# A change to a kernel

A Trainium2 kernel in raw Bass. Each change is traced through the code before it is run; then its result is given, and at the end why.

## The inputs

From the reference program:

~~~python
kernel_name = 'mk_recurrent_d2_jaxref_r8_d5fcc0'
~~~

The reference program's inputs, by name, type and shape:

~~~text
L0_attn_x: float32 [8, 256, 128]
L0_attn_W_in: float32 [256, 128]
L0_attn_W_conv: float32 [128, 1, 4]
L0_attn_b_conv: float32 [128]
L0_attn_W_xproj: float32 [32, 128]
L0_attn_W_dt: float32 [128, 128]
L0_attn_b_dt: float32 [128]
L0_attn_A_log: float32 [128, 16]
L0_attn_ln_gamma: float32 [128]
L0_attn_ln_beta: float32 [128]
L0_attn_W_out: float32 [128, 128]
L0_attn_b_out: float32 [128]
L0_ffn_Wr: float32 [128, 8]
L0_ffn_br: float32 [8]
L0_ffn_ln_g: float32 [128]
L0_ffn_ln_b: float32 [128]
L0_ffn_W1: float32 [8, 128, 512]
L0_ffn_b1: float32 [8, 512]
L0_ffn_W2: float32 [8, 512, 128]
L0_ffn_b2: float32 [8, 128]
L1_attn_in_proj_w: float32 [512, 128]
L1_attn_conv_w: float32 [256, 1, 4]
L1_attn_conv_b: float32 [256]
L1_attn_x_proj_w: float32 [192, 64]
L1_attn_dt_proj_w: float32 [256, 16]
L1_attn_dt_proj_b: float32 [256]
L1_attn_A_log: float32 [256, 16]
L1_attn_Dskip: float32 [256]
L1_attn_out_proj_w: float32 [128, 256]
L1_ffn_w_router: float32 [128, 8]
L1_ffn_w_gating: float32 [128, 8]
L1_ffn_w_gate: float32 [8, 128, 512]
L1_ffn_w_up: float32 [8, 128, 512]
L1_ffn_w_down: float32 [8, 512, 128]
~~~

## The kernel

This version passes the check below. Parts that the changes do not touch are left out, as marked.

~~~python
import concourse.bass as bass
from concourse import mybir
from contextlib import ExitStack
F32 = mybir.dt.float32
F32R = mybir.dt.float32r
ALU = mybir.AluOpType
ACT = mybir.ActivationFunctionType
AXX = mybir.AxisListType.X
B, L, D = 8, 256, 128
NB = 2
T = NB * L
PAIRS = B // NB
TT = T // 128
E, FT = 8, 4
UNITS = E * FT
N = 16
KC = 4
J1 = 2
C1 = J1 * N
Y_BANK, OUT_BANK, HID_BANK, DRIVE_BANK, UP_BANK, DX_BANK, HEAD_BANK = 0, 1, 2, 4, 5, 6, 7
RING = 4
SIX = 6
HIDS = 2
ROWS = 4
CWR = 2
LATE = 6
LAG1 = 3
RING_Y = 3
GATE_TEMP = 0.1
EPS = 1e-5
V0 = dict(conv=0, bconv=4, bdt=5, alog=6, gam=22, bet=23, lng=24, lnb=25)
V0_COLS = 26
V1 = dict(conv=0, bconv=8, bdt=10, alog=12, dskip=44)
V1_COLS = 46
NT = PAIRS * TT
BLOCK = 256
BLOCKS = (B * L - E) // BLOCK + E
PACK = dict(w1=FT * 128, w2=FT * D, b1=FT, b2=D)
PACK_COLS = sum(PACK.values())
ROUTE = dict(before=128, iota=NT * E, steps=E * E, blocks=BLOCKS * E, lane=1)
PE0 = {1: "xin", 9: "z", 13: "dt", 15: "row"}
# ... lines 42 to 54 stand in the diff
ACT1 = {5: "xn", 7: "xnT", 10: "lexp", 14: "row0", 15: "cwT", 19: "dt0", 21: "row1", 23: "dt1", 26: "ln", 29: "hand xr",
        30: "dec0"}
DVE1 = {1: "stat1", 2: "var1", 4: "xn", 9: "lmax", 11: "soft1", 12: "soft2", 13: "soft3", 21: "rest0", 24: "rest1",
        29: "del0", 30: "low"}
POOL1 = {2: "var1", 22: "less0", 25: "less1"}
XW_SLOT = 30
SPARED = 4
FIRST_GATES = [125, 127]
CH0 = [UNITS * i + (2 * c if i < PAIRS - 1 else int(1.5 * c)) for i in range(PAIRS) for c in range(N)]
CHUNKS1 = [c if c < 8 else c - 1 for c in range(C1)]
SCAN1 = [at + 1 for at in CHUNKS1]
DECAYS1 = [[c for c in range(2, C1) if FT * e + 3 <= SCAN1[c] <= FT * e + 6] for e in range(E)]
PLACE = [k % SIX for k in range(UNITS - FT)] + [0, 1, 4, 5]
SUM_LAG1 = 4
GROUP_OF = [2 if i in (1,) else 1 for i in range(PAIRS)]
GROUPS0 = [list(range(N * i + k, N * i + k + GROUP_OF[i])) for i in range(PAIRS) for k in range(0, N, GROUP_OF[i])]
GROUP0 = {g: n for n, group in enumerate(GROUPS0) for g in group}
SUM0_AT = [CH0[group[-1]] + (4 if len(group) > 1 else max(3, 5 - group[0] % N) if group[0] >= N else 3) for group in GROUPS0]
PRODS = 2
LAST_GROUPS = [list(range(k, k + 4)) for k in range(0, 28, 4)] + [[28, 29], [30], [31]]
LAST_OF = {c: n for n, group in enumerate(LAST_GROUPS) for c in group}
LAST_SUM_AT = [max(CHUNKS1[group[-1]] + (4 if len(group) > 1 else 3), LATE + 1) for group in LAST_GROUPS]
LAST_Y = [LAST_OF[N * m + N - 1] + 1 for m in range(J1)]
FINISH_Y0 = CHUNKS1[N - 1] + SUM_LAG1 + 1
DVE_TAIL = {36: "y", 39: "yn1 yn2", 42: "shift"}
PE_TAIL = {37: "y", 44: "yn", 46: "s"}
POOL_TAIL = {40: "yn2"}
ACT_TAIL = {43: "yn", 45: "ynT", 47: "s"}
DVE_TAIL_LAST = PE_TAIL_LAST = POOL_TAIL_LAST = ACT_TAIL_LAST = {}
FIRST_LATE = 10
DVE_LATE0 = {0: "y", 3: "yn1 yn2", 5: "shift", 7: "ynT", 9: "s gated"}
PE_LATE0 = {1: "y", 6: "yn", 8: "s"}
POOL_LATE0 = {4: "yn2", 9: "out"}
ACT_LATE0 = {5: "yn"}
BY_ACT = 2
SCATTER_AT = [k // 4 for k in range(NT)]
# ... lines 91 to 97 stand in the diff
GATHER_AT = [80, 88, 96, 115]
TANH_AT = [85, 93, 102, 120]
GATE_AT = [87, 95, 104, 122]
GATED_AT = [88, 96, 114]
AHEAD = 4
FIRST_DVE = 10
SUMMED_BY = [GROUP0[N * i + N - 1] + 1 for i in range(PAIRS)]
PRODUCT_OF = []
for group in GROUPS0:
    free = range(RING_Y if len(group) == 1 else RING_Y - 1)
    PRODUCT_OF.append(min(free, key=lambda k: max([n for n, at in enumerate(PRODUCT_OF) if at == k], default=-1)))
def added(n):
    return sum(1 for group in GROUPS0[:n + 1] if len(group) > 1)
def product_before(n, k):
    return max([m for m in range(n) if PRODUCT_OF[m] == k], default=-1) + 1
CB_RING = 6
CB_OF = [g % CB_RING if g < 9 * CB_RING else (0, 1, 2, 3, 5)[(g - 9 * CB_RING) % 5] for g in range(PAIRS * N)]
def cb_before(g):
    earlier = [n for n in range(min(g, PAIRS * N)) if CB_OF[n] == (CB_OF[g] if g < PAIRS * N else g - PAIRS * N)]
    return earlier[-1] if earlier else None
def cb_use(g):
    return CB_OF[:g + 1].count(CB_OF[g])
EARLY = dict(ident=128, vec0=V0_COLS, w_in0=2 * D, w_r0=E, w_dt0=D, w_row0=96, vec1=V1_COLS)
LATER = dict(w_out0=D, w_in1=2 * J1 * 128, w_r1=2 * E, w_row1=J1 * 96, w_out1=J1 * D)
SETUP_DVE = 16
def now(slots, u):
    if isinstance(slots, dict):
        return slots.get(u, "").split()
    return [c for c, at in enumerate(slots) if at == u]
def steps(slots):
    return " ".join(slots.values()).split()
def tile_of(step):
    digits = [c for c in step if c.isdigit()]
    return int(digits[0]) if digits else 0
def pair_tail(own, last, s):
    i, u = divmod(s, UNITS)
    found = [(i, name) for name in now(last, u)] if i == PAIRS - 1 else []
    return ([(i - 1, name) for name in now(own, u + UNITS)] if i > 0 else []) + found
BANK0 = "xin z dt row".split()
BANK1 = "xnT logits xi0 row0 cwT xi1 dt0 z0 row1 dt1 z1".split()
BANK10 = list(BANK_OF10)
def bank_order(j):
    return BANK10 if j == 0 else BANK1
STREAM = [item for e in range(E) for item in ([EXTRA[e]] if e in EXTRA else []) + list(range(FT * e, FT * e + FT))]
assert len(STREAM) % HIDS == 0
def stream_bank(item):
    return HID_BANK + STREAM.index(item) % HIDS
def stream_before(item, extras):
    items = [k for k in STREAM if extras or isinstance(k, int)]
    at, bank = STREAM.index(item), stream_bank(item)
    earlier = [k for k in items if stream_bank(k) == bank and STREAM.index(k) < at]
# ... lines 149 to 151 left out
def mixture_bank(i):
    return OUT_BANK if i == PAIRS - 1 else HEAD_BANK
# ... lines 154 to 167 left out
        self.sem, self.per0, self.per1, self.start = sem, per0, per1, start
    def at0(self, i, n):
        return i * self.per0 + n + self.start
    def at1(self, i, n):
        return i * self.per1 + n + self.start + PAIRS * self.per0
class Chain:
    def __init__(self, eng, sem):
        self.eng, self.sem, self.n = eng, sem, 0
# ... lines 176 to 179 left out
def build(nc, x, out, x1, crow, cwrow, sorted_in, sorted_out, w):
    ctx = ExitStack()
    with ctx:
        sb = lambda name, shape, dt=F32: ctx.enter_context(nc.sbuf_tensor(name, shape, dt))
# ... lines 184 to 189 left out
        bank = [ctx.enter_context(nc.psum_tensor(f"bank{k}", [128, 512], F32)) for k in range(8)]
# ... lines 191 to 212 left out
        xt, xn = sb("xt", [128, TT, D]), sb("xn", [128, TT, D])
        XNP = sb("XNP", [128, NB, KC - 1 + L])
        XNT = XNP[:, :, KC - 1:]
# ... lines 216 to 231 left out
        lg, lexp = sb("lg", [128, 2 * TT, E]), sb("lexp", [128, 2 * TT, E])
        lmax, lsum, linv = sb("lmax", [128, 2 * TT]), sb("lsum", [128, 2 * TT]), sb("linv", [128, 2 * TT])
        cw = sb("cw", [128, TT, E])
        cwT = sb("cwT", [E, T])
# ... lines 236 to 240 left out
        XH, XL, XR = sb("XH", [128, T], F32R), sb("XL", [128, T], F32R), sb("XR", [128, T])
# ... lines 242 to 244 left out
        fill, owner = sb("fill", [128, E, E]), sb("owner", [128, BLOCKS, E])
        slot_f, owner_f = sb("slot_f", [128, NT]), sb("owner_f", [128, BLOCKS])
        slot_of, rows_of = sb("slot_of", [128, NT], mybir.dt.int32), sb("rows_of", [128, BLOCKS], mybir.dt.int32)
        delta = sb("delta", [128, J1, T])
        dx = bank[DX_BANK][:, :]
        CB = sb("CB", [128, ROWS, 2, T])
        decay, state = sb("decay", [128, SIX, T]), sb("state", [128, RING, T])
        drive = bank[DRIVE_BANK][:, :]
# ... lines 253 to 258 left out
        x_cols = [xt[:, :, :].rearrange("p k d -> p (k d)"), xn[:, :, :].rearrange("p k d -> p (k d)"),
# ... lines 260 to 317 left out
        xh_ready, xl_ready, xr_ready = sig("xh_ready", 0, 1), sig("xl_ready", 0, 1), sig("xr_ready", 0, 1)
# ... lines 319 to 338 left out
        def tail_bank(i):
            return bank[Y_BANK if i == PAIRS - 1 else UP_BANK]
# ... lines 341 to 347 left out
        def by_batch(ap):
            return ap.rearrange("p (b l) -> p b l", b=NB)
# ... lines 350 to 357 left out
        def extra_bank(j, name):
            return bank[BANK_OF10[name] if first_pair(j) else stream_bank(name)][:, :]
        def head_bank(j, name):
            return bank[BANK_OF10[name] if first_pair(j) else HEAD_BANK]
        def first_pair(j):
            return isinstance(j, int) and j == 0
# ... lines 364 to 370 left out
        def _(sp):
            tokens = lambda ap, i: ap[i * T:i * T + T, :].rearrange("(k p) d -> p k d", p=128)
            def load_gate(e):
                if e >= 2:
                    sp.wait_ge(wl_ready.sem, wl_ready.at0(0, e - 1))
                if e == 0:
                    sp.wait_ge(cv_ready.sem, cv_ready.at0(0, 1))
                sp.dma_start(stage[:, e % 2, :], w["Wg"][e]).then_inc(stage_in[e].sem, 16)
# ... lines 379 to 386 left out
            def load_cb0(g):
# ... lines 388 to 391 left out
                src = crow[(g // N) % 2, 0, g % N:g % N + 1, :, :].rearrange("n k t -> n (k t)")
                sp.dma_start(cb_pair(g).rearrange("p k t -> p (k t)"), src.to_broadcast((128, 2 * T))).then_inc(cb0_in[CB_OF[g]].sem, 16)
            def load_cb1(j, c):
# ... lines 395 to 401 left out
                for h in range(2):
                    src = crow[j % 2, m, N * h + n:N * h + n + 1, :, :].rearrange("n k t -> n (k t)")
                    dst = CB[64 * h:64 * h + 64, c % ROWS, :, :].rearrange("p k t -> p (k t)")
                    sp.dma_start(dst, src.to_broadcast((64, 2 * T))).then_inc(cb_in[c % ROWS].sem, 16)
            def send_rows(j, layer, m):
                sp.wait_ge(*(use0(head_read, j, "row") if layer == 0 else use1(head_read, j, f"row{m}")))
                count = N if layer == 0 else 2 * N
                for k, at in enumerate((0, 64)):
                    sp.dma_start(crow[j % 2, m, 0:count, k, :], rows[at:at + count, m, :]).then_inc(rows_out[m].sem, 16)
            def load_block(b):
                if b == 0:
                    for k in range(TT):
                        sp.wait_ge(scattered[k].sem, scattered[k].at0(0, 16 * PAIRS))
                if b >= 2:
                    sp.wait_ge(blk_turned.sem, blk_turned.at0(0, b - 1))
                src = sorted_in[BLOCK * b:BLOCK * b + BLOCK, :].rearrange("(k p) d -> p k d", p=128)
                sp.dma_start(blk_x[:, b % 2, :, :], src).then_inc(blk_in[b % 2].sem, 16)
            def store_block(b):
                sp.wait_ge(blk_out_ready.sem, blk_out_ready.at0(0, b + 1))
                dst = sorted_out[BLOCK * b:BLOCK * b + BLOCK, :].rearrange("(k p) d -> p k d", p=128)
                sp.dma_start(dst, blk_out[:, b % 2, :, :]).then_inc(blk_out_done[b % 2].sem, 16)
            def load_cw(j, e):
                if j == 0 and e == 0:
                    sp.wait_ge(state_used.sem, state_used.at0(0, max(g for g in range(PAIRS * N) if CB_OF[g] == ROWS) + 1))
                if j > 0 or e >= CWR:
                    sp.wait_ge(xw_ready.sem, xw_ready.at1(j, e - CWR + 1))
                if e == 0:
                    sp.wait_ge(cw_out.sem, cw_out.at1(j, 16))
                src = cwrow[j % 2, e:e + 1, :].to_broadcast((128, T))
                sp.dma_start(cwb[:, e % CWR, :], src).then_inc(cw_in[e % CWR].sem, 16)
            def send_cw(j):
                sp.wait_ge(*use1(head_read, j, "cwT"))
                sp.dma_start(cwrow[j % 2, :, :], cwT[:, :]).then_inc(cw_out.sem, 16)
            def send_out(i, layer):
                at = out_ready.at0 if layer == 0 else out_ready.at1
                sp.wait_ge(out_ready.sem, at(i, 1))
                sp.dma_start(tokens(x1 if layer == 0 else out, i), so_tile(i) if layer == 0 else so[:, :, :]).then_inc(x_out.sem, 16)
            def load_residual(i, layer):
                at = out_ready.at0 if layer == 0 else out_ready.at1
                sp.wait_ge(out_ready.sem, at(i, 0))
                sp.dma_start(xr[:, :, :], tokens(x if layer == 0 else x1, i)).then_inc(r_in.sem, 16)
            sp.dma_start(x_rows[:, 0, :, :], tokens(x, 0)).then_inc(rows_in[0].sem, 16)
            sp.dma_start(early[:, :], w["early"]).then_inc(early_in.sem, 16)
            for q in range(1, PAIRS):
                sp.dma_start(x_rows[:, q, :, :], tokens(x, q)).then_inc(rows_in[q].sem, 16)
            sp.dma_start(brb[:, :], w["br0"].to_broadcast((128, E))).then_inc(br_in.sem, 16)
            sp.dma_start(route, w["route"]).then_inc(route_in.sem, 16)
            sp.wait_ge(zero_ready.sem, zero_ready.at0(0, 1))
            zeros = yfT[:, 0:D].rearrange("p (a d) -> p a d", a=1).to_broadcast((128, 2 * BLOCKS, D))
            sp.dma_start(sorted_in.rearrange("(k p) d -> p k d", p=128), zeros).then_inc(zero_in.sem, 16)
            sp.dma_start(bout[:, :], w["b_out0"].to_broadcast((128, D))).then_inc(late_in.sem, 16)
            sp.dma_start(w_dt1[:, :], w["w_dt1"]).then_inc(late_in.sem, 16)
            sp.dma_start(later[:, :], w["later"]).then_inc(late_in.sem, 16)
            for k in range(KC):
                dst = w_cv[:, k, :] if k < KC - 1 else xw[:, 0, 0:J1 * 128]
                sp.dma_start(dst, w["conv1"][k:k + 1, :].to_broadcast((128, J1 * 128))).then_inc(cv_in.sem, 16)
# ... lines 458 to 465 stand in the diff
                for b in now(LOAD_AT, s):
# ... lines 467 to 477 stand in the diff
                        send_rows(0, 1, int(step[3]))
                if s == UP_AT[-1] + 2:
                    load_residual(0, 0)
                for j in now(GATED_AT, s - 3):
                    send_out(j, 0)
                    load_residual(j + 1, 0)
                if s == GATED_AT[0] + 5:
                    load_x(0)
                for e in range(2, E):
                    if s == 3 * UNITS + 4 + e:
                        load_wu(e)
                if s == GATED_AT[1] + 8:
                    sp.wait_ge(x_out.sem, x_out.at0(2, 0))
                    load_wu(0)
                    load_wu(1)
                if s == DOWN_AT[-1] + 6:
                    sp.wait_ge(blk_down.sem, blk_down.at0(0, BLOCKS))
                for e in range(E):
                    if s == (DOWN_AT[-1] + 6 + e if e < 6 else 3 * UNITS + 2 + e):
                        if e == 6:
                            sp.wait_ge(yT_ready.sem, yT_ready.at0(3, 0))
                        load_wd(e)
            for i in range(PAIRS):
                last = i == PAIRS - 1
                if i > 0:
                    load_cw(i, 1)
                for c in range(ROWS):
                    load_cb1(i, c)
                if i == 0:
                    load_cw(0, 0)
                    load_x(1)
                    load_cw(0, 1)
                for u in range(UNITS):
                    if u == LATE + 1 and i + 2 < PAIRS:
                        load_x(i + 2)
                    if u == (LATE if i else FIRST_LATE):
                        send_out(i - 1 if i else PAIRS - 1, int(i > 0))
                        if i == PAIRS - 1:
                            sp.wait_ge(x_out.sem, x_out.at0(PAIRS, 0))
                        load_residual(i, 1)
                    for step in ([] if last else now(ACT1, u)):
                        if step == "cwT":
                            send_cw(i + 1)
                        if step in ("row0", "row1"):
                            send_rows(i + 1, 1, int(step[3]))
                    for c in now(CHUNKS1, u - 1):
                        if c + ROWS < C1:
# ... lines 525 to 532 left out
        def _(dve):
            v = nc.vector
            step = Chain(dve, dve_step)
            def split_low(e):
                dve.wait_ge(wh_ready.sem, wh_ready.at0(0, e + 1))
                v.tensor_tensor(wl[:, e, :], stage[:, e % 2, :], wh[:, e, :].bitcast(F32), ALU.subtract).then_inc(wl_ready.sem, 1)
            def row_sums(src):
                for k in range(TT):
                    last = v.bn_stats(stats[:, k, :], src[:, k, :])
# ... lines 542 to 548 left out
            def normalise(dst, src, means, root, ready):
                for k in range(TT):
                    last = v.tensor_scalar(dst[:, k, :], src[:, k, :], means[:, k, 0:1], root[:, k:k + 1], ALU.subtract, ALU.mult)
# ... lines 552 to 578 left out
            def route_logits():
# ... lines 580 to 582 left out
                step(v.tensor_tensor(by_tile(lg0), by_tile(bank[OUT_BANK][:, 0:NT * E]), br_all, ALU.add))
                step(v.tensor_reduce(best[:, :], by_tile(lg0), AXX, ALU.max))
                v.tensor_tensor(by_tile(lg0), by_tile(lg0), over_e(best[:, :]), ALU.subtract).then_inc(lg0_ready.sem, 1)
# ... lines 586 to 596 left out
            def route_slots():
# ... lines 598 to 600 left out
                behind, total = bank[UP_BANK][:, 0:NT * E], bank[UP_BANK][:, NT * E:2 * NT * E]
# ... lines 602 to 607 left out
                step(v.tensor_tensor(first_slot[:, :], end_block[:, :], n_blocks[:, :], ALU.subtract))
# ... lines 609 to 614 left out
                ends_ = end_block[:, :].rearrange("p (a e) -> p a e", a=1).to_broadcast((128, BLOCKS, E))
                step(v.tensor_tensor(owner[:, :, :], ends_, r_blocks.rearrange("p (b e) -> p b e", b=BLOCKS), ALU.is_le))
# ... lines 617 to 619 left out
            def tap(m, k, col, ready):
                cv = by_batch(conv[:, m, :])
# ... lines 622 to 627 left out
            def rounding(m, at_u):
                dve.wait_ge(sp_u_ready.sem, at_u)
                v.scalar_tensor_tensor(out=sp_e[:, m, :], in0=sp_u[:, m, :], scalar=1.0, in1=sp_e[:, m, :],
                                       op0=ALU.subtract, op1=ALU.subtract).then_inc(sp_c_ready.sem, 1)
            def head0(name, j):
# ... lines 633 to 641 left out
                if name == "zx":
                    dve.wait_ge(*use0(head_ps, j, "z"))
                    dve.wait_ge(xs_ready.sem, xs_ready.at0(j, 1))
                    v.tensor_tensor(xs[:, 1, :], xs[:, 0, :], bank[HEAD_BANK][:, :], ALU.mult).then_inc(head_read.sem, 1)
# ... lines 646 to 686 left out
            def tail(i, name):
                if name == "y":
                    dve.wait_ge(summed.sem, summed.at0(0, SUMMED_BY[i]))
                    v.tensor_tensor(yT[:, 0, :], x_tile(i), bank[Y_BANK][:, :], ALU.add).then_inc(yT_ready.sem, 1)
# ... lines 691 to 720 left out
            def slot0(s):
# ... lines 722 to 731 left out
                for k, name in pair_tail(DVE_TAIL, DVE_TAIL_LAST, s):
                    tail(k, name)
                for e in now(SPLIT_LOW_AT, s):
                    split_low(e)
                for k in now(GATE_AT, s):
                    gate0(k)
                for k in now(GATED_AT, s):
                    gated0(k)
                for name in now(DVE10 if i == PAIRS - 1 else DVE0, u):
                    (head1 if i == PAIRS - 1 else head0)(name, 0 if i == PAIRS - 1 else i + 1)
            def late0(i, u):
                for name in now(DVE_LATE0, u):
                    tail(i, name)
            def head1(name, j):
                m = tile_of(name)
                if name == "stat1":
                    dve.wait_ge(x_in.sem, x_in.at1(j, 16))
                    row_sums(xt)
                if name == "var1":
                    variance(mv, veps[:, :], var_ready)
                if name == "xn":
                    dve.wait_ge(xn_ready.sem, xn_ready.at1(j, 0))
                    dve.wait_ge(rstd_ready.sem, rstd_ready.at1(j, 1))
                    v.scalar_tensor_tensor(out=shift[:, :], in0=mv[:, :, 0], scalar=-1.0, in1=rstd[:, :],
                                           op0=ALU.mult, op1=ALU.mult).then_inc(shift_ready.sem, 1)
                if name == "lmax":
                    dve.wait_ge(*use1(head_ps, j, "logits"))
                    lps = bank[HEAD_BANK][:, 0:2 * TT * E].rearrange("p (k e) -> p k e", e=E)
                    step(v.tensor_reduce(lmax[:, :], lps, AXX, ALU.max))
                    v.tensor_tensor(lg[:, :, :], lps, over_e(lmax[:, :]), ALU.subtract).then_inc(head_read.sem, 1)
                if name == "soft1":
                    dve.wait_ge(lexp_ready.sem, lexp_ready.at1(j, 1))
                    step(v.tensor_reduce(lsum[:, :], lexp[:, :, :], AXX, ALU.add))
                    step(v.reciprocal(linv[:, :], lsum[:, :]))
                    step(v.tensor_tensor(lexp[:, :, :], lexp[:, :, :], over_e(linv[:, :]), ALU.mult))
                if name == "soft2":
                    step(v.tensor_tensor(cw[:, :, :], lexp[:, 0:TT, :], lexp[:, TT:, :], ALU.mult))
                    step(v.tensor_reduce(lsum[:, 0:TT], cw[:, :, :], AXX, ALU.add))
                    step(v.tensor_scalar(lsum[:, 0:TT], lsum[:, 0:TT], 1e-9, None, ALU.add))
                if name == "soft3":
                    step(v.reciprocal(linv[:, 0:TT], lsum[:, 0:TT]))
                    v.tensor_tensor(cw[:, :, :], cw[:, :, :], over_e(linv[:, 0:TT]), ALU.mult).then_inc(choice_ready.sem, 1)
                if name in ("rest0", "rest1"):
                    rounding(m, sp_u_ready.at1(j, m + 1))
                if name == "low":
                    low1(j)
                if name == "del0":
# ... lines 779 to 785 stand in the diff
                dve.wait_ge(down_done.sem, down_done.at1(i, u - 1))
                v.tensor_tensor(hid[:, u % 2, :], sg[:, PLACE[u], :], bank[up_bank(i, u)][:, :], ALU.mult).then_inc(hid_ready.sem, 1)
            def finish_y(i, m):
                dve.wait_ge(kept_ready.sem, kept_ready.at1(i, 1))
                if i == PAIRS - 1:
                    dve.wait_ge(summed.sem, summed.at0(0, len(GROUPS0) + LAST_Y[m]))
                    v.tensor_tensor(yT[:, m, :], xd[:, m, :], bank[HEAD_BANK][:, :], ALU.add).then_inc(yT_ready.sem, 1)
                else:
                    dve.wait_ge(group_ready.sem, group_ready.at1(i, m + 1))
                    v.tensor_tensor(yT[:, m, :], xd[:, m, :], product[:, m, :], ALU.add).then_inc(yT_ready.sem, 1)
                if m == 1:
                    dve.wait_ge(yT_ready.sem, yT_ready.at1(i, 2))
                    dve.wait_ge(yz_ready.sem, yz_ready.at1(i, 1))
                    v.tensor_tensor(yT[:, 1, :], yT[:, 1, :], szm[:, 1, :], ALU.mult).then_inc(yz_ready.sem, 1)
            def slot1(i, u, head=None, j=None, late=None):
                at = in1(i)
                if late and late is not first_late:
                    late(u)
                for k, c in enumerate(now(CHUNKS1, u - 1)):
                    if k > 0:
                        form_drive(at, c, c // N, J1)
                    scan(at, c)
                if u >= 2:
                    finish_hidden(i, u - 2)
                if u == 0:
                    form_dx(at, 0, 0, 0, 0)
                    for c in now(CHUNKS1, u):
                        form_drive(at, c, 0, J1)
                if u > 0:
                    for c in now(CHUNKS1, u)[:1]:
                        if c == N:
                            form_dx(at, 1, 1, 1, N)
                        form_drive(at, c, c // N, J1)
                if late is first_late:
                    late(u)
                if u == FINISH_Y0:
                    finish_y(i, 0)
                if i + 1 < PAIRS:
                    for name in now(DVE1, u):
                        head1(name, i + 1)
            def late1(i, u):
                if u < 2:
                    finish_hidden(i, UNITS - 2 + u)
                if u == 3:
                    finish_y(i, 1)
                if u == 5:
                    dve.wait_ge(tg_ready.sem, tg_ready.at1(i, 1))
                    v.scalar_tensor_tensor(out=g[:, :, :], in0=tg[:, :, :], scalar=1.0, in1=tiles(bank[mixture_bank(i)][:, :]),
                                           op0=ALU.add, op1=ALU.mult).then_inc(g_ready.sem, 1)
                if u == 5:
# ... lines 836 to 838 left out
                    v.tensor_tensor(so[:, :, :], g[:, :, :], tiles(bank[Y_BANK][:, :]), ALU.mult).then_inc(gated.sem, 1)
# ... lines 840 to 850 left out
            for k in range(SIX):
                v.memset(by_batch(decay[:, k, :])[:, :, 0:1], 0.0).then_inc(setup_dve.sem, 1)
# ... lines 853 to 896 left out
        def _(pool):
# ... lines 898 to 924 left out
            def fetch(i):
                if i == 0:
                    for k in range(2):
                        pool.wait_ge(blk_out_done[k].sem, blk_out_done[k].at0(0, 16 * len(range(k, BLOCKS, 2))))
# ... lines 929 to 933 left out
            def log_less(m, at_c):
                pool.wait_ge(sp_c_ready.sem, at_c)
                p.tensor_tensor(sp_x[:, m, :], sp_x[:, m, :], sp_e[:, m, :], ALU.subtract).then_inc(sp_x_ready.sem, 1)
# ... lines 937 to 939 left out
            def head1(name, j):
                if name == "var1":
# ... lines 942 to 1022 left out
            def slot0(s):
# ... lines 1024 to 1033 left out
                for b in now(PACK_AT, s):
# ... lines 1035 to 1049 left out
            def weigh_tokens(i, e):
                if e == 0 and first_pair(i):
                    pool.wait_ge(*use1(head_read, i, "xnT"))
                if e == (2 if first_pair(i) else 0):
# ... lines 1054 to 1056 left out
                if first_pair(i) and e < 2:
                    p.tensor_tensor(by_batch(xw[:, e % 2, :]), XNT, by_batch(cwb[:, e % CWR, :]), ALU.mult).then_inc(xw_ready.sem, 1)
# ... lines 1059 to 1116 left out
        def _(act):
            a = nc.scalar
            step = Chain(act, act_step)
            hb = bank[HEAD_BANK]
# ... lines 1121 to 1123 left out
            def shifted(dst, src, root_, shift_, ready, done):
                act.wait_ge(*ready)
                for k in range(TT):
                    last = a.activation(dst[:, k, :], src[:, k, :], ACT.Identity, bias=shift_[:, k:k + 1], scale=root_[:, k:k + 1])
# ... lines 1128 to 1133 left out
            def copy_x(q):
                act.wait_ge(xnT_ps.sem, xnT_ps.at0(0, q + 1))
                a.activation(x_tile(q), bank[HID_BANK + q % 2][:, :], ACT.Copy).then_inc(xnT_read.sem, 1)
            def first_tap(m, col, at_pad, at_delta):
                act.wait_ge(*at_pad)
                act.wait_ge(delta_ready.sem, at_delta)
                a.activation(by_batch(conv[:, m, :]), xpad[:, m, :, 0:L], ACT.Identity, bias=col("bconv", m),
                             scale=col("conv", KC * m)).then_inc(tap_ready.sem, 1)
            def softplus(src, m, bdt, at_x, at_delta, at_l):
                act.wait_ge(sp_x_ready.sem, at_x)
                act.wait_ge(delta_ready.sem, at_delta)
                step(a.activation(sp_e[:, m, :], src[:, :], ACT.Abs, bias=bdt))
                a.activation(sp_x[:, m, :], src[:, :], ACT.Relu, bias=bdt).then_inc(head_read.sem, 1)
# ... lines 1147 to 1149 left out
            def head0(name, j):
                if name == "xin":
                    act.wait_ge(*use0(head_ps, j, "xin"))
                    a.activation(xpad[:, 0, :, KC - 1:], by_batch(hb[:, :]), ACT.Copy).then_inc(head_read.sem, 1)
# ... lines 1154 to 1165 left out
                if name == "row":
                    act.wait_ge(*use0(head_ps, j, "row"))
                    act.wait_ge(rows_out[0].sem, rows_out[0].at0(j, 0))
                    a.activation(rows[:, 0, :], hb[0:96, :], ACT.Copy).then_inc(head_read.sem, 1)
            def head1(name, j):
                m = tile_of(name)
                if name == "xn":
# ... lines 1173 to 1175 left out
                    for k in range(TT):
                        last = a.activation(xn[:, k, :], xt[:, k, :], ACT.Identity, bias=shift[:, k:k + 1], scale=rstd[:, k:k + 1])
                    last.then_inc(xn_ready.sem, 1)
                if name == "xnT":
                    act.wait_ge(*use1(head_ps, j, "xnT"))
                    act.wait_ge(xr_ready.sem, xr_ready.at1(j, 0))
                    act.wait_ge(xl_ready.sem, xl_ready.at1(j, 0))
                    if j == 1:
                        act.wait_ge(xw_ready.sem, xw_ready.at1(0, 2))
                    a.activation(XNT, by_batch(hb[:, :]), ACT.Copy).then_inc(head_read.sem, 1)
                if name in ("xs0", "xs1"):
                    act.wait_ge(*use1(head_ps, j, f"xi{m}"))
                    act.wait_ge(kept_ready.sem, kept_ready.at1(j, 0))
                    act.wait_ge(dx_ready.sem, dx_ready.at1(j, 0 if m == 1 or first_pair(j) else -1))
                    a.activation(xs[:, m, :], extra_bank(j, f"xi{m}"), ACT.Silu, bias=col1("bconv", m)).then_inc(head_read.sem, 1)
                if name == "xr":
                    act.wait_ge(yT_ready.sem, yT_ready.at1(j, 0 if first_pair(j) else -1))
                    act.wait_ge(xw_ready.sem, xw_ready.at1(j, 0))
                    a.activation(by_batch(XR[:, :]), XNT, ACT.Copy).then_inc(xr_ready.sem, 1)
                if name == "lexp":
                    act.wait_ge(*use1(head_read, j, "logits"))
                    a.activation(lexp[:, 0:TT, :], lg[:, 0:TT, :], ACT.Exp)
                    a.activation(lexp[:, TT:, :], lg[:, TT:, :], ACT.Exp, scale=1.0 / GATE_TEMP).then_inc(lexp_ready.sem, 1)
                if name in ("sz0", "sz1"):
# ... lines 1200 to 1202 left out
                if name == "cwT":
                    act.wait_ge(*use1(head_ps, j, "cwT"))
                    act.wait_ge(cw_out.sem, cw_out.at1(j, 0))
                    a.activation(cwT[:, :], head_bank(j, "cwT")[0:E, :], ACT.Copy).then_inc(head_read.sem, 1)
                if name in ("row0", "row1"):
# ... lines 1208 to 1210 left out
                if name == "ln":
                    act.wait_ge(sp_c_ready.sem, sp_c_ready.at1(j, J1))
                    a.activation(sp_l[:, :, :], sp_u[:, :, :], ACT.Ln).then_inc(sp_l_ready.sem, 1)
                    if first_pair(j):
                        a.activation(warm[:, :], ones[:, :], ACT.Exp)
                if name == "hand":
# ... lines 1217 to 1220 left out
                if name in ("dt0", "dt1"):
                    act.wait_ge(*use1(head_ps, j, name))
                    softplus(head_bank(j, name), m, col1("bdt", m), sp_x_ready.at1(j, 0), delta_ready.at1(j, 0), sp_l_ready.at1(j, 0))
            def hand_over1(i):
                act.wait_ge(*use1(head_read, i, "xnT"))
                act.wait_ge(hid_ps.sem, hid_ps.at1(i, 0))
                a.activation(by_batch(XH[:, :]), XNT, ACT.Copy).then_inc(xh_ready.sem, 1)
            def keep(i):
                act.wait_ge(*use1(head_read, i, "xi1"))
# ... lines 1230 to 1232 left out
                act.wait_ge(*use1(head_read, i, "z1"))
                act.wait_ge(yz_ready.sem, yz_ready.at1(i, 0))
                a.activation(szm[:, :, :], sz[:, :, :], ACT.Copy, scale=0.5).then_inc(kept_ready.sem, 1)
            def exponential(at, c, m, negA, free):
                act.wait_ge(delta_ready.sem, at(delta_ready, m + 1))
                act.wait_ge(state_ready.sem, at(state_ready, free))
                a.activation(by_batch(decay[:, PLACE[c], :])[:, :, 1:], by_batch(delta[:, m, :])[:, :, 1:], ACT.Exp,
                             scale=negA[:, c:c + 1]).then_inc(decay_ready.sem, 1)
            def decay0(g):
# ... lines 1242 to 1244 left out
                a.activation(by_batch(place0(g))[:, :, 1:], by_batch(delta[:, (g // N) % 2, :])[:, :, 1:], ACT.Exp,
# ... lines 1246 to 1248 left out
            def turn_in(b):
# ... lines 1250 to 1252 left out
                a.activation(blk_xT[:, b % 2, :], bank[HID_BANK][:, 0:BLOCK], ACT.Identity, bias=col0("lnb"), scale=col0("lng")).then_inc(blk_xT_ready.sem, 1)
            def relu(b):
                if b >= 2:
                    act.wait_ge(blk_down.sem, blk_down.at0(0, b - 1))
                for f in range(FT):
                    act.wait_ge(blk_up.sem, blk_up.at0(0, FT * b + 2 * (f // 2) + 2))
                    half_bank = bank[HID_BANK + f // 2][:, BLOCK * (f % 2):BLOCK * (f % 2) + BLOCK]
                    a.activation(blk_h[:, b % 2, f, :], half_bank, ACT.Relu, bias=pack[:, b % PACKS, FT * (128 + D) + f:FT * (128 + D) + f + 1]).then_inc(blk_relu.sem, 1)
            def take_out(b):
# ... lines 1262 to 1264 left out
                a.activation(blk_out[:, b % 2, :, :], bank[OUT_BANK][:, 0:BLOCK].rearrange("p (k d) -> p k d", k=2), ACT.Copy).then_inc(blk_out_ready.sem, 1)
# ... lines 1266 to 1272 left out
            def slot0(s):
# ... lines 1274 to 1283 left out
                for name in now(ACT10 if i == PAIRS - 1 else ACT0, u):
# ... lines 1285 to 1289 left out
                for e in now(SPLIT_AT, s):
# ... lines 1291 to 1311 left out
            def silu(i, u):
                act.wait_ge(hid_ps.sem, hid_ps.at1(i, u + 1))
                act.wait_ge(hid_ready.sem, hid_ready.at1(i, freed(u, i)))
                a.activation(sg[:, PLACE[u], :], bank[stream_bank(u)][:, :], ACT.Silu).then_inc(silu_ready.sem, 1)
# ... lines 1316 to 1337 left out
            def late1(i, u):
                if u == 2:
                    act.wait_ge(down_done.sem, down_done.at1(i, UNITS))
                    a.activation(yfT[:, :], bank[OUT_BANK][:, :], ACT.Copy).then_inc(yfT_ready.sem, 1)
                if u == 4:
                    act.wait_ge(yf_ps.sem, yf_ps.at1(i, 1))
                    a.activation(tg[:, :, :], tiles(bank[mixture_bank(i)][:, :]), ACT.Tanh, scale=0.5).then_inc(tg_ready.sem, 1)
# ... lines 1345 to 1362 left out
            head0("row", 0)
# ... lines 1364 to 1380 left out
        def _(pe):
            t = nc.tensor
            hb = bank[HEAD_BANK]
            def transposes(dst, src, done):
                for k in range(TT):
                    last = t.transpose(dst[:, 128 * k:128 * k + 128], src(k), ident[:, :])
# ... lines 1387 to 1389 left out
            def turn(q):
# ... lines 1391 to 1393 left out
                transposes(bank[HID_BANK + q % 2], lambda k: x_rows[:, q, k, :], xnT_ps)
            def logits(q):
                pe.wait_ge(xnT_read.sem, xnT_read.at0(0, q + 1))
                for k in range(TT):
                    at = E * (TT * q + k)
                    last = t.matmul(bank[OUT_BANK][:, at:at + E], x_tile(q)[:, 128 * k:128 * k + 128], w_r0[:, :], start=True, stop=True)
                last.then_inc(logits_ps.sem, 1)
            def rank():
                pe.wait_ge(onehot_ready.sem, onehot_ready.at0(0, 1))
                pe.wait_ge(route_in.sem, route_in.at0(0, 16))
                t.matmul(bank[UP_BANK][:, 0:NT * E], r_before, onehot, start=True, stop=True)
                t.matmul(bank[UP_BANK][:, NT * E:2 * NT * E], ones128[:, :], onehot, start=True, stop=True).then_inc(rank_ps.sem, 1)
            def head0(name, j):
# ... lines 1407 to 1414 left out
                if name == "row":
                    head_product(hb[0:96, :], w_row0[:, :], xs[:, 1, :])
            def turn_block(b):
# ... lines 1418 to 1422 left out
                for k in range(2):
                    last = t.transpose(bank[HID_BANK][:, 128 * k:128 * k + 128], blk_x[:, b % 2, k, :], ident[:, :])
                last.then_inc(blk_turned.sem, 1)
            def up_block(b):
                pe.wait_ge(blk_xT_ready.sem, blk_xT_ready.at0(0, b + 1))
                pe.wait_ge(pack_in[b % PACKS].sem, pack_in[b % PACKS].at0(0, 16 * (b // PACKS + 1)))
                for f in range(FT):
                    if b >= 1 and f % 2 == 0:
                        pe.wait_ge(blk_relu.sem, blk_relu.at0(0, FT * (b - 1) + f + 2))
                    dst = bank[HID_BANK + f // 2][:, BLOCK * (f % 2):BLOCK * (f % 2) + BLOCK]
                    t.matmul(dst, pack[:, b % PACKS, 128 * f:128 * f + 128], blk_xT[:, b % 2, :], start=True, stop=True).then_inc(blk_up.sem, 1)
            def down_block(b):
# ... lines 1435 to 1439 left out
                for k in range(2):
                    dst = bank[OUT_BANK][:, 128 * k:128 * k + 128]
# ... lines 1442 to 1446 left out
            def head_free(j, name):
                order = bank_order(j)
                earlier = order[:order.index(name)]
                if first_pair(j):
                    same = [k for k in earlier if BANK_OF10[k] == BANK_OF10[name]]
                else:
                    same = [k for k in earlier if k not in EXTRA.values()]
                pe.wait_ge(head_read.sem, head_read.at1(j, order.index(same[-1]) + 1 if same else 0))
            def extra_free(j, name):
                if first_pair(j):
                    head_free(j, name)
                    if BANK_OF10[name] == OUT_BANK:
                        pe.wait_ge(blk_out_ready.sem, blk_out_ready.at0(0, BLOCKS))
                    return
                before = stream_before(name, True)
                pe.wait_ge(silu_ready.sem, silu_ready.at1(j - 1, before + 1))
            def project(j, name, taps):
                m = int(name[2])
                dst = extra_bank(j, name[:3])
                for k in taps:
                    w_k = w_cv[:, k, :] if k < KC - 1 else w_in1[:, 0:J1 * 128]
                    ins = t.matmul(by_batch(dst), w_k[:, 128 * m:128 * m + 128], XNP[:, :, k:k + L], start=(k == 0), stop=(k == KC - 1))
                if KC - 1 in taps:
                    ins.then_inc(head_ps.sem, 1)
            def head1(name, j):
                item = name[:3] if name[:2] == "xi" else name
                if item not in BANK1:
                    return
                if name in ("xi0", "xi1", "xi0a", "xi1a", "z0", "z1"):
                    extra_free(j, item)
                elif item not in EXTRA.values():
                    head_free(j, name)
                if name == "xnT":
                    if not first_pair(j):
                        pe.wait_ge(g_ready.sem, g_ready.at1(j, -1))
                    pe.wait_ge(xn_ready.sem, xn_ready.at1(j, 1))
                    transposes(hb, lambda k: xn[:, k, :], head_ps)
                if name in ("xi0", "xi0a"):
                    pe.wait_ge(*use1(head_read, j, "xnT"))
                    if first_pair(j):
                        pe.wait_ge(cv_ready.sem, cv_ready.at0(0, 1))
                if name in ("xi0", "xi1"):
                    project(j, name, range(KC))
                if name in ("xi0a", "xi1a"):
                    project(j, name, range(KC // 2))
                if name in ("xi0b", "xi1b"):
                    project(j, name, range(KC // 2, KC))
                if name in ("z0", "z1"):
# ... lines 1495 to 1500 stand in the diff
                                        w_r1[:, E * kind:E * kind + E], start=True, stop=True)
                    last.then_inc(head_ps.sem, 1)
                if name == "cwT":
                    pe.wait_ge(choice_ready.sem, choice_ready.at1(j, 1))
                    for k in range(TT):
                        last = t.transpose(head_bank(j, name)[0:E, 128 * k:128 * k + 128], cw[:, k, :], ident[:, :])
                    last.then_inc(head_ps.sem, 1)
                m = int(name[-1]) if name[-1] in "01" else 0
                if name in ("row0", "row1"):
                    pe.wait_ge(*use1(head_read, j, f"xi{m}"))
                    head_product(head_bank(j, name)[0:96, :], w_row1[:, 96 * m:96 * m + 96], xs[:, m, :])
                if name in ("dt0", "dt1"):
                    pe.wait_ge(*use1(head_read, j, f"row{m}"))
                    head_product(head_bank(j, name)[:, :], w_dt1[32:64, 128 * m:128 * m + 128], rows[32:64, m, :])
            def three_passes(dst, e, f, stop):
                ws = slice(128 * f, 128 * f + 128)
                t.matmul(dst, wh[:, e, ws], XH[:, :], start=True, stop=False)
                t.matmul(dst, wh[:, e, ws], XL[:, :], start=False, stop=False)
                return t.matmul(dst, wl[:, e, ws], XH[:, :], start=False, stop=stop)
            def sum_product(n):
                group = GROUPS0[n]
                i, c = divmod(group[0], N)
                if c == 0:
                    pe.wait_ge(yT_ready.sem, yT_ready.at0(i, 0))
                if len(group) == 1:
                    pe.wait_ge(state_used.sem, state_used.at0(0, group[0] + 1))
                else:
                    pe.wait_ge(product_ready.sem, product_ready.at0(0, added(n)))
                t.matmul(bank[Y_BANK][:, :], ident[:, :], product[:, PRODUCT_OF[n], :], start=(c == 0), stop=(group[-1] % N == N - 1)).then_inc(summed.sem, 1)
            def sum_last(n):
                group = LAST_GROUPS[n]
                if n == 0:
                    pe.wait_ge(g_ready.sem, g_ready.at1(PAIRS - 1, 0))
                    pe.wait_ge(head_read.sem, head_read.at1(PAIRS, 0))
                if n == LAST_Y[0]:
                    pe.wait_ge(yT_ready.sem, yT_ready.at1(PAIRS - 1, 1))
                if len(group) == 1:
                    pe.wait_ge(state_used.sem, state_used.at1(PAIRS - 1, group[0] + 1))
                else:
                    pe.wait_ge(last_ready.sem, last_ready.at0(0, added_last(group[-1] + 1)))
                t.matmul(bank[HEAD_BANK][:, :], ident[:, :], product[:, n % PRODS, :], start=(n in (0, LAST_Y[0])),
                         stop=(n + 1 in LAST_Y)).then_inc(summed.sem, 1)
            def gate1(i, u):
                e, f = u // FT, u % FT
                if u == 0:
                    pe.wait_ge(xl_ready.sem, xl_ready.at1(i, 1))
                    if first_pair(i):
                        pe.wait_ge(*use1(head_read, 0, "cwT"))
# ... lines 1549 to 1557 left out
                three_passes(bank[stream_bank(u)][:, :], e, f, True).then_inc(hid_ps.sem, 1)
# ... lines 1559 to 1576 left out
            def slot0(s):
# ... lines 1578 to 1580 left out
                for name in now(PE10 if i == PAIRS - 1 else PE0, u):
# ... lines 1582 to 1588 left out
                for b in now(UP_AT, s):
# ... lines 1590 to 1592 left out
            def transpose_mixture(i, at, last_read):
                pe.wait_ge(yfT_ready.sem, at(yfT_ready, 1))
                pe.wait_ge(head_read.sem, last_read)
                transposes(bank[mixture_bank(i)], lambda k: yfT[:, 128 * k:128 * k + 128], yf_ps)
# ... lines 1597 to 1599 left out
            def up1(i, u):
# ... lines 1601 to 1613 left out
                t.matmul(bank[up_bank(i, u)][:, :], wu[:, e, 128 * f:128 * f + 128], xw[:, e % 2, :], start=True, stop=True).then_inc(up_ps.sem, 1)
            def down1(i, u):
# ... lines 1616 to 1622 left out
                ins = t.matmul(bank[OUT_BANK][:, :], wd[:, u, :], hid[:, u % 2, :], start=(u == 0), stop=(u == UNITS - 1))
# ... lines 1624 to 1653 left out
            def late1(i, u):
# ... lines 1655 to 1663 left out
                if u == 4:
                    pe.wait_ge(yz_ready.sem, yz_ready.at1(i, J1))
                    pe.wait_ge(hid_ready.sem, hid_ready.at1(i, UNITS + (SPARED - 1 if i + 1 < PAIRS else 0)))
                    for k in range(TT):
                        for m in range(J1):
                            last = t.matmul(bank[Y_BANK][:, 128 * k:128 * k + 128], yT[:, m, 128 * k:128 * k + 128], w_out1[:, m, :],
# ... lines 1670 to 1676 left out
            logits(0)
            head0("z", 0)
            logits(1)
            turn(2)
            turn(3)
            logits(2)
            logits(3)
            head0("dt", 0)
            head0("row", 0)
# ... lines 1686 to 1706 left out
def program(nc, x, out, w):
    x1 = nc.dram_tensor("x1", (B * L, D), F32, kind="Internal").ap()
    crow = nc.dram_tensor("crow", (2, J1, 2 * N, 2, T), F32, kind="Internal").ap()
    cwrow = nc.dram_tensor("cwrow", (2, E, T), F32, kind="Internal").ap()
    sorted_in = nc.dram_tensor("sorted_in", (BLOCKS * BLOCK, D), F32, kind="Internal").ap()
    sorted_out = nc.dram_tensor("sorted_out", (BLOCKS * BLOCK, D), F32, kind="Internal").ap()
    build(nc, x, out, x1, crow, cwrow, sorted_in, sorted_out, w)
def kernel(**inputs):
# ... lines 1715 to 1728 left out
    c["route"] = np.concatenate([(lane[:, None] < lane[None, :]) - np.ones((128, 128)), np.tile(experts, (128, NT)),
                                 np.tile(BLOCK * experts, (128, E)), np.tile(np.repeat(np.arange(BLOCKS), E), (128, 1)),
# ... lines 1731 to 1772 left out
~~~

## The check

Each version is built for the chip and then run in the instruction-level simulator with its race detector on. The run must end, and the outputs must be finite and agree with the reference within bounds. A version can fail by a data race, a semaphore race, a deadlock, NaN or inf, wrong values, a read of memory that it has not written, or a refusal by the build. The simulator fills memory that was never written with NaN and refuses most reads of bytes that still belong to an earlier tile.

## Change 1, to the kernel above

~~~diff
--- before.py
+++ after.py
@@ -42,13 +42,13 @@
 ACT0 = {2: "xin", 8: "th", 14: "dt", 16: "row", 19: "ln"}
 DVE0 = {4: "tap1", 5: "tap2", 6: "tap3", 9: "xs", 11: "zx", 17: "rest", 21: "delta"}
 POOL0 = {18: "less"}
-PE10 = {5: "xnT", 8: "logits xi0", 9: "xi1", 10: "z0", 11: "z1", 14: "row0", 15: "row1", 17: "dt0", 18: "dt1", 19: "cwT"}
-ACT10 = {4: "xn", 6: "xnT", 10: "lexp", 12: "xs0 xs1 sz0 sz1", 15: "row0", 16: "row1", 18: "dt0", 19: "dt1", 20: "cwT", 21: "hand",
+PE10 = {5: "xnT", 8: "xi0", 9: "logits xi1", 10: "z0", 11: "z1", 14: "row0", 15: "row1", 17: "dt0", 18: "dt1", 19: "cwT"}
+ACT10 = {4: "xn", 6: "xnT hand", 11: "lexp", 12: "xs0 xs1 sz0 sz1", 15: "row0", 16: "row1", 18: "dt0", 19: "dt1", 20: "cwT",
          23: "ln", 29: "dec0"}
-DVE10 = {1: "stat1", 2: "var1", 3: "xn", 9: "lmax", 12: "soft1", 13: "soft2", 14: "soft3", 20: "rest0", 21: "rest1",
-         23: "low", 26: "del0"}
+DVE10 = {1: "stat1", 2: "var1", 3: "xn", 7: "low", 10: "lmax", 12: "soft1", 13: "soft2", 14: "soft3", 20: "rest0", 21: "rest1",
+         26: "del0"}
 POOL10 = {2: "var1", 21: "less0", 22: "less1"}
-BANK_OF10 = dict(xnT=7, logits=7, xi0=2, xi1=3, z0=1, z1=7, row0=2, row1=3, dt0=1, dt1=7, cwT=2)
+BANK_OF10 = dict(xnT=7, xi0=2, logits=7, xi1=3, z0=1, z1=7, row0=2, row1=3, dt0=1, dt1=7, cwT=2)
 EXTRA = {3: "xi0", 4: "xi1", 5: "z0", 6: "z1"}
 PE1 = {6: "xnT", 8: "logits", 9: "xi0a", 10: "xi0b", 13: "row0 xi1a", 15: "cwT xi1b", 17: "dt0", 18: "z0",
        20: "row1", 22: "dt1 z1"}
@@ -91,7 +91,9 @@
 UP_AT = [20 + 3 * b if b < 4 else 17 + 4 * b for b in range(BLOCKS)]
 TURN_AT, TURN_IN_AT = [at - 2 for at in UP_AT], [at - 1 for at in UP_AT]
 RELU_AT, DOWN_AT, TAKE_AT = ([at + lag for at in UP_AT] for lag in (1, 3, 4))
-PACK_AT, LOAD_AT, STORE_AT = ([at + lag for at in UP_AT] for lag in (-6, -5, 6))
+PACK_AT, LOAD_AT = ([at + lag for at in UP_AT] for lag in (-6, -5))
+STORE_AT = [at + (8 if b < BLOCKS - 2 else 6) for b, at in enumerate(UP_AT)]
+ROWS_AT = 18
 PACKS = 3
 SPLIT_AT = [30 + 8 * e for e in range(E)]
 SPLIT_LOW_AT = [at + 4 for at in SPLIT_AT]
@@ -458,8 +460,13 @@
             send_rows(0, 0, 0)
             for g in range(CB_RING):
                 load_cb0(g)
+            load_gate(0)
+            load_gate(1)
             for s in range(PAIRS * UNITS):
                 i, u = divmod(s, UNITS)
+                for e in now(SPLIT_AT, s + 10):
+                    if e >= 2:
+                        load_gate(e)
                 for g in range(CB_RING, PAIRS * N):
                     if s == CH0[cb_before(g)] + (4 if g < 3 * N else 3):
                         load_cb0(g)
@@ -467,11 +474,9 @@
                     load_block(b)
                 for b in now(STORE_AT, s):
                     store_block(b)
-                for e in now(SPLIT_AT, s + 11):
-                    load_gate(e)
-                for step in now(ACT10 if i == PAIRS - 1 else ACT0, u):
-                    if step == "row":
-                        send_rows(i + 1, 0, 0)
+                if u == ROWS_AT and i + 1 < PAIRS:
+                    send_rows(i + 1, 0, 0)
+                for step in now(ACT10 if i == PAIRS - 1 else {}, u):
                     if step == "cwT":
                         send_cw(0)
                     if step in ("row0", "row1"):
@@ -779,7 +784,8 @@
                     form_delta(lambda signal, n: signal.at1(j, n), 0, 0, J1, decay_ready.at0(PAIRS - 1, 0) if first_pair(j) else decay_ready.at1(j, -N))
             def low1(i):
                 dve.wait_ge(xh_ready.sem, xh_ready.at1(i, 1))
-                v.tensor_tensor(by_batch(XL[:, :]), XNT, by_batch(XH[:, :].bitcast(F32)), ALU.subtract).then_inc(xl_ready.sem, 1)
+                src = by_batch(bank[HEAD_BANK][:, :]) if first_pair(i) else XNT
+                v.tensor_tensor(by_batch(XL[:, :]), src, by_batch(XH[:, :].bitcast(F32)), ALU.subtract).then_inc(xl_ready.sem, 1)
             def finish_hidden(i, u):
                 dve.wait_ge(up_ps.sem, up_ps.at1(i, u + 1))
                 dve.wait_ge(silu_ready.sem, silu_ready.at1(i, u + 1))
@@ -1495,6 +1501,8 @@
                     m = J1 + int(name[-1])
                     t.matmul(by_batch(extra_bank(j, name)), w_in1[:, 128 * m:128 * m + 128], XNT, start=True, stop=True).then_inc(head_ps.sem, 1)
                 if name == "logits":
+                    if first_pair(j):
+                        pe.wait_ge(xl_ready.sem, xl_ready.at1(j, 1))
                     for k in range(2 * TT):
                         kind, tile = k // TT, k % TT
                         last = t.matmul(hb[:, E * k:E * k + E], xn_tile(tile),
~~~

### Trace

1. The hunks, in order.
 - Slot tables: `PE10` puts `xi0` before `logits` (8, then 9). `ACT10` moves `hand` to 6 and `lexp` to 11. `DVE10` moves `low` to 7 and `lmax` to 10. `BANK_OF10` lists `xi0` before `logits`, with bank numbers unchanged. Semaphores touched include head_ps, head_read, xh_ready, xl_ready.
 - `STORE_AT` is later for early blocks, and `ROWS_AT = 18` is new.
 - SP: `load_gate(0)` and `load_gate(1)` go before the loop, the others at `SPLIT_AT - 10`. They touch stage, stage_in, wl_ready, cv_ready.
 - SP: `send_rows(i + 1, 0, 0)` moves to u = 18, touching rows, crow, rows_out.
 - `low1`: for the first pair, reads bank 7 instead of XNT.
 - PE `logits`: for the first pair, adds a wait on xl_ready.

2. `low1` operands. The subtract takes one PSUM input (bank 7) and one SBUF input (XH), and writes SBUF XL. The Trainium skill (PSUM page) allows a VectorE instruction one PSUM tensor input, so the form is legal. The new shape is `by_batch` over 512 columns, the same as XH. Legal.

3. Is bank 7 still xnT when DVE reads it, and does another engine touch it meanwhile? ACT copies bank 7 to XNT and increments head_read. `hand_over1` waits `use1(head_read, i, "xnT")` before writing XH and incrementing xh_ready. The body of `hand` is left out, but this helper is printed. DVE waits `xh_ready.at1(i, 1)`, so ACT's bank 7 read is over. The next PE writer of bank 7 is `logits`, because `xi0` is in bank 2. It now waits `xl_ready.at1(j, 1)`. These accesses to the bank are ordered by that new line.

4. Can that wait cycle? PE xnT at 5 feeds ACT xnT and hand at 6, which feed DVE low at 7, which feeds PE logits at 9. None of the printed waits on this path points to later work. `hand_over1` waits `hid_ps.at1(i, 0)`, the base count for the layer. No cycle here.

5. Gate loads. For e = 2, SPLIT_AT is 46, so the load is at s = 36. It needs wl_ready 1, from `split_low(0)` at SPLIT_AT[0] + 4 = 34. For e = 7 the split is at 86, the load is at s = 76, and `split_low(5)` is at 74. Each buffer has been read before its reload, since `split_low` waits wh_ready, which follows the high split. For e = 0 the load waits `cv_ready.at0(0, 1)` before the SP loop. The code that increments cv_ready is left out, so whether it comes early enough stays unsettled.

6. Row sends. ACT writes rows at slot 16 and SP sends at slot 18 after `use0(head_read, j, "row")`. For i = 0, 1, 2 this gives `send_rows(1..3, 0, 0)`, the same three as before. For i = 3, `ACT10` still drives row0, row1 and cwT. Stores are only later: early blocks at +8, the last two at +6. With b at 4 apart, block b stores at UP_AT[b] + 8 and the take-out of b + 2 is at UP_AT[b] + 12. No problem in these numbers.

7. Head counts. `bank_order(0)` is `BANK10 = list(BANK_OF10)`. It was xnT, logits, xi0, xi1, ... and is now xnT, xi0, logits, xi1, ... On the producer side, PE increments head_ps for xnT (1), xi0 (2), logits (3), xi1 (4). `xs0` then waits for 2 and `lmax` for 3, if `use1` takes index + 1. That matches the new PE order.

8. Does head_read follow the same order? Its increments for pair 0 of layer 1 are:
 - ACT `xnT` at slot 6, count 1.
 - DVE `lmax` at slot 10, count 2: `v.tensor_tensor(lg...) .then_inc(head_read.sem, 1)`.
 - ACT `xs0` at slot 12, count 3; then `xs1`, count 4.
 The read order is xnT, logits, xi0, while the table now says xnT, xi0, logits. Before the change both orders agreed.

9. Which waits use the logits position? ACT `lexp` has `act.wait_ge(*use1(head_read, j, "logits"))`. The definition of `use1` is left out. However, `head_free` spells the same numbering: `head_read.at1(j, order.index(same[-1]) + 1 ...)`. The `BANK1` table, used through the same helper, also has a single order for both signals. So logits is count base + 3, where it was base + 2.

10. Can base + 3 arrive before `lexp`? ACT runs its stream in order, and the slots are `11: "lexp"` and `12: "xs0 xs1 sz0 sz1"`. By slot 11 the available increments are ACT xnT and DVE lmax, which makes base + 2. The third can only be a reader of xi0, xi1, z or a later product. The first of these is `xs0`, which stands behind `lexp` on the same ACT stream. DVE has no other layer-1 head_read increment in its printed head steps; `soft1` itself waits `lexp_ready.at1(j, 1)`. In `softplus` the increment is on ACT too, at slots 18 and 19.

11. Might leftover layer-0 increments fill the count? `at1` adds `PAIRS * self.per0`, which counts all the layer-0 reads exactly, so no surplus exists. Might PE supply one? PE does not increment head_read in the printed code. ACT therefore waits on its own later instruction and stops for good. DVE then stops at `soft1`, and PE at `row0` waiting for xi0's read.

12. Other effects of the swap: `row0` on PE waits head_read for xi0 at base + 2, which `lmax` could meet before `xs0` has written xs. This would be a wrong or racy wait, but `row0` is at PE slot 14. `z1` at slot 11 waits logits as base + 3 through `head_free`, and PE stalls there first, because count 3 never comes. So the weaker `row0` wait is not reached before the stop.

13. Weighing. The bank 7 read by `low1` is closed by the new xl_ready wait. The cv_ready timing is open but would also end as a hang. The head_read numbering leaves ACT's `lexp` waiting for base + 3 with only base + 2 reachable, on every schedule, given the index + 1 rule that `head_free` shows. The mismatched `row0` wait ranks below it. The forecast is a deadlock.

Verdict before the run: it deadlocks (chance of passing: 5 in 100).

### Result

The version deadlocked.

~~~text
DeadlockException: Deadlock detected!
simulate(): machine quiescent with 30 timeline(s) still parked — deadlock:
  core 0 I-1719: parked on SemWait { wait: SyncWait { sync_type: semaphore, id: 200, ant_name: Some("lexp_ready"), wait_mode: sem_ge_imm, wait_value: Some(2), wait_reg: None }, receive_overhead_ns: 7 }
  core 0 I-310: parked on SemWait { wait: SyncWait { sync_type: semaphore, id: 215, ant_name: Some("state_used"), wait_mode: sem_ge_imm, wait_value: Some(58), wait_reg: None }, receive_overhead_ns: 0 }
  core 0 I-4075: parked on SemWait { wait: SyncWait { sync_type: semaphore, id: 214, ant_name: Some("state_ready"), wait_mode: sem_ge_imm, wait_value: Some(58), wait_reg: None }, receive_overhead_ns: 8 }
  core 0 I-5719: parked on SemWait { wait: SyncWait { sync_type: semaphore, id: 195, ant_name: Some("head_read"), wait_mode: sem_ge_imm, wait_value: Some(20), wait_reg: None }, receive_overhead_ns: 8 }
  core 0 I-7427: parked on SemWait { wait: SyncWait { sync_type: semaphore, id: 195, ant_name: Some("head_read"), wait_mode: sem_ge_imm, wait_value: Some(20), wait_reg: None }, receive_overhead_ns: 29 }
[cut]
~~~

## Trying a fix

Steps 8 to 10 found it: the message's two `head_read` waits for 20 are likely `lexp` and `z1`, and `lexp_ready` 2 is `soft1`. The read order must become xnT, xi0, logits: `xs0` before `lexp`, and `lmax` after `xs0`, which also closes step 12's `row0` count.

~~~diff
--- before.py
+++ after.py
@@ -44,5 +44,5 @@
 POOL0 = {18: "less"}
 PE10 = {5: "xnT", 8: "xi0", 9: "logits xi1", 10: "z0", 11: "z1", 14: "row0", 15: "row1", 17: "dt0", 18: "dt1", 19: "cwT"}
-ACT10 = {4: "xn", 6: "xnT hand", 11: "lexp", 12: "xs0 xs1 sz0 sz1", 15: "row0", 16: "row1", 18: "dt0", 19: "dt1", 20: "cwT",
+ACT10 = {4: "xn", 6: "xnT hand", 10: "xs0", 11: "lexp", 12: "xs1 sz0 sz1", 15: "row0", 16: "row1", 18: "dt0", 19: "dt1", 20: "cwT",
          23: "ln", 29: "dec0"}
 DVE10 = {1: "stat1", 2: "var1", 3: "xn", 7: "low", 10: "lmax", 12: "soft1", 13: "soft2", 14: "soft3", 20: "rest0", 21: "rest1",
@@ -762,4 +762,6 @@
                 if name == "lmax":
                     dve.wait_ge(*use1(head_ps, j, "logits"))
+                    if first_pair(j):
+                        dve.wait_ge(*use1(head_read, j, "xi0"))
                     lps = bank[HEAD_BANK][:, 0:2 * TT * E].rearrange("p (k e) -> p k e", e=E)
                     step(v.tensor_reduce(lmax[:, :], lps, AXX, ALU.max))
~~~

The first pair's reads now run `xnT`, `xs0`, `lmax`, `xs1`, each ordered after the one before, so base + 3 arrives before `lexp` and each count names its reader. The new DVE wait at slot 10 needs ACT slot 10 and PE slot 8, which need only earlier printed DVE work. Later pairs keep `BANK1`. Left-out waits, the earlier write of `xs`, and the earlier `hand` could hide a second fault; that weighs less than the cure. Chance of passing: 80 in 100.

The patched version passed the check.

The run confirms that the deadlock is gone; the patched version was not run on a chip. It cures the fault, keeping `xi0` before `logits`. It makes `lmax` wait for `xs0`, which before came after `lexp` and so after `lmax`; no run tested that wait or the earlier `xs0` alone. The forecast's "need only earlier printed DVE work" is false: `head1` also makes `xi0` wait for the `head_read` count of `xnT`, which ACT supplies. Assigning the message's waits guessed at left-out helpers.

## Why change 1 failed

For each count to stand for its own name, the k-th name in the order list must be the k-th to be read as well as the k-th to be produced. The rule comes from `BANK10 = list(BANK_OF10)` and the index + 1 in `head_free`. Before the change, `lmax` supplied the second read and `xs0` the third, as listed. A chip would hang too: the Trainium skill's hang page names unsatisfiable semaphore waits as a cause.

The trace in hindsight. Steps 8 to 10 decided it, with the true cause. Step 11 is false in "PE at `row0` waiting for xi0's read": PE reaches `z1` at slot 11 before `row0` at 14 and stops there, as step 12 says. Step 9 took `use1`'s numbering from `head_free`, as its definition is left out; the passing run agrees with it. Step 5's doubt about cv_ready is settled for the simulator: the patched version keeps both hoisted gate loads and passes. The weak `row0` wait of step 12 is gone there too, since `lmax` now comes after `xs0`.

To carry over. When a table's key order numbers a shared counting semaphore, check any reordering against the order of the readers' increments as well as the producer's. Look for a wait whose count only a later instruction on the same queue can supply.
